# A change to a kernel

A Trainium2 kernel in raw Bass. Each change is traced through the code before it is run; then its result is given, and at the end why.

## The inputs

From the reference program:

~~~python
kernel_name = 'mk_seq_preln_d1_jaxref_r4_4bebd8'
~~~

The reference program's inputs, by name, type and shape:

~~~text
L0_attn_x: float32 [4, 2048, 256]
L0_attn_Wq: float32 [256, 128]
L0_attn_bq: float32 [128]
L0_attn_Wk: float32 [256, 128]
L0_attn_bk: float32 [128]
L0_attn_Wv: float32 [256, 128]
L0_attn_bv: float32 [128]
L0_attn_Wa: float32 [256, 1]
L0_attn_ba: float32 [1]
L0_attn_Wb: float32 [256, 1]
L0_attn_bb: float32 [1]
L0_attn_Wg: float32 [256, 128]
L0_attn_bg: float32 [128]
L0_attn_Wo: float32 [128, 256]
L0_attn_bo: float32 [256]
L0_ffn_gamma_x: float32 [256]
L0_ffn_gamma_slot: float32 [256]
L0_ffn_slot_embeds: float32 [8, 128, 256]
L0_ffn_w1: float32 [256, 1024]
L0_ffn_w2: float32 [1024, 256]
~~~

## The kernel

This version passes the check below. Parts that the changes do not touch are left out, as marked.

~~~python
import math
from contextlib import ExitStack
import concourse.bass as bass
import numpy as np
from concourse import mybir
F32 = mybir.dt.float32
F16 = mybir.dt.float16
ALU = mybir.AluOpType
ACT = mybir.ActivationFunctionType
AX = mybir.AxisListType
P = 128
B = 4
T = 2048
D = 256
C = 128
KD = D // P
NCH = T // P
KVW = 2 * C + 2
# ... lines 19 to 30 left out
WSCALE = 64.0
ESHIFT = 12 * math.log(2)
PARTS3 = ((0, 0), (0, 1), (1, 0))
BS = 16
# ... lines 35 to 41 stand in the diff
CONSTW = C_EYE + BS
def constants():
    s, t = np.arange(P)[:, None], np.arange(P)[None, :]
# ... lines 45 to 50 left out
def attention(nc, io, x1_dram, X_dram, M_dram, ident_m, ident16, seT, w1s, w2s, XT0):
    held = []
    with ExitStack() as ctx:
        def sb(name, shape, dt=F32):
            return ctx.enter_context(nc.sbuf_tensor(name, shape, dt))
# ... lines 56 to 63 left out
        wqg = sb("wqg", [P, KD, 2 * C])
        wkv2 = [sb(f"wkv_{n}", [P, KD, KVW], F16) for n in "hl"]
        wqg2 = [sb(f"wqg_{n}", [P, KD, 2 * C], F16) for n in "hl"]
        wo = sb("wo", [P, D])
        bkv = sb("bkv", [P, KVW])
        bq = sb("bq", [P, 1])
        bg = sb("bg", [P, 1])
# ... lines 71 to 86 left out
        qT = two("qT", [P, B, P])
        qTg = two("qTg", [P, B, P])
        gateT = two("gateT", [P, B, P])
        ab = sb("ab", [P, B, 2])
        db = sb("db", [P, B, P])
        junk = sb("junk", [P, B, C])
        kn2 = sb("kn2", [P, B])
        krn = sb("krn", [P, B])
        kh = two("kh", [P, B, C])
        khd = two("khd", [P, B, C])
# ... lines 97 to 108 left out
        X0 = sb("X0", [P, B, C])
        S = sb("S", [P, B, C])
        R = sb("R", [P, B, C])
        U = sb("U", [P, B, C])
# ... lines 113 to 140 left out
        bank = [ctx.enter_context(nc.psum_tensor(f"a_bank{n}", [P, 512], F32)) for n in range(8)]
        by_batch = [k[:, :].rearrange("p (b t) -> p b t", b=B) for k in bank]
# ... lines 143 to 151 left out
        (stats_ok, mv_ok, rstd_a, rstd_ok, shift_ok, xn_ok, xnT_ps, xhT_ok, xlT_ok, kv_ps, kv_ok, kn_ok,
         krn_a, krn_ok, kh_ok, ab_ok, q_ps, q_ok, gate_ps, gate_ok, alpha_ps, db_ok, gam_ok, gbc_ok, kT_ps, kT_ok,
         kk_ps, M_ok, kTg_ok, qTg_ok, khd_ok, moff_ok, xres_ok) = map(sem, (
             "stats_ok mv_ok rstd_a rstd_ok shift_ok xn_ok xnT_ps xhT_ok xlT_ok kv_ps kv_ok kn_ok "
             "krn_a krn_ok kh_ok ab_ok q_ps q_ok gate_ps gate_ok alpha_ps db_ok gam_ok gbc_ok kT_ps kT_ok "
             "kk_ps M_ok kTg_ok qTg_ok khd_ok moff_ok xres_ok").split())
        (M_out, Mrep_in, tmp_ok, col_ok, base_ok, Z0_ok, ZT_ps, ZT_ok, P1T_ps, P1T_ok, Z_ps, Z_ok) = map(sem, (
            "M_out Mrep_in tmp_ok col_ok base_ok Z0_ok ZT_ps ZT_ok P1T_ps P1T_ok Z_ps Z_ok").split())
        (kr_ps, rt_ps, X0_ok, S_ok, U_ps, U_ok, UT_ps, UT_ok, R_ps, R_ok, sc_ps, PT_ok, OT_ps, OT_ok, y_ps, x1_ok,
         x1_out, stats2_ok, mv2_ok, guard_ok, var2_ok, rvar_ok, shift2_a, shift2_ok, xf_ok, Xh_ok, Xl_ok,
         X_out) = map(sem, (
             "kr_ps rt_ps X0_ok S_ok U_ps U_ok UT_ps UT_ok R_ps R_ok sc_ps PT_ok OT_ps OT_ok y_ps x1_ok "
# ... lines 164 to 166 left out
             "ident_in XT0_in mix_in sq_ok sn_g srn_ok gxs_ok slg_ok slh_ok sll_ok "
             "w1g_ok w1h_ok w2h_ok seT_ps seT_ok").split())
        N_CONSTS = 13 * 16
# ... lines 170 to 187 stand in the diff
            return v if isinstance(v, int) else eng.snap(eng.to_reg(v))
        def x_arrived(c, q):
            return 8 * (c - q) + 16
# ... lines 191 to 193 left out
        def _(sp):
            def load(c, q):
                if later(c, 2):
                    n = value(sp, c - 1)
                    sp.wait_ge(xn_ok, n)
                    sp.wait_ge(xres_ok, n)
                sp.dma_start(x[q][:, :, :], io["L0_attn_x"][:, bass.ds(c * P, P), :].rearrange("b p d -> p b d"))\
                    .then_inc(x_in[q], 16)
            def blocks_out(c):
                sp.wait_ge(M_ok, c + 1)
                for e in range(NBK):
                    sp.dma_start(M_dram[e],
                                 M[e * BS:(e + 1) * BS, :, e * BS:(e + 1) * BS]).then_inc(M_out, 16)
            def blocks_in(c):
                out, used = value(sp, 16 * NBK * (c + 1)), value(sp, c)
                sp.wait_ge(M_out, out)
                if later(c, 1):
# ... lines 211 to 217 stand in the diff
                    .then_inc(x1_out, 16)
            def store_high(c):
                n = value(sp, c + 1)
# ... lines 221 to 235 left out
            load(0, 0)
            sp.dma_start(const[:, C_ID:C_ID + P], io["const"][:, C_ID:C_ID + P]).then_inc(ident_in, 16)
            for dst, src in (
                (wkv[:, :, 0:C], io["L0_attn_Wk"].rearrange("(k p) n -> p k n", p=P)),
                (wkv[:, :, C:2 * C], io["L0_attn_Wv"].rearrange("(k p) n -> p k n", p=P)),
                (wkv[:, :, 2 * C:2 * C + 1], io["L0_attn_Wa"].rearrange("(k p) n -> p k n", p=P)),
                (wkv[:, :, 2 * C + 1:], io["L0_attn_Wb"].rearrange("(k p) n -> p k n", p=P)),
# ... lines 243 to 246 left out
            load(1, 1)
            for dst, src in (
                (slots_in, io["L0_ffn_slot_embeds"].rearrange("e p d -> p e d")),
                (gx[:, :], bcast(io["L0_ffn_gamma_x"], D)),
                (gs[:, :], bcast(io["L0_ffn_gamma_slot"], D)),
                (gx_col[:, :], io["L0_ffn_gamma_x"].rearrange("(k p) -> p k", p=P)),
                (w1_in, io["L0_ffn_w1"].rearrange("(k p) n -> p k n", p=P)),
# ... lines 254 to 267 stand in the diff
                    store_high(i)
                if local:
# ... lines 270 to 276 stand in the diff
        def _(pool):
            pool.dma_start(bq[:, :], io["L0_attn_bq"].rearrange("(p n) -> p n", n=1),
                           allow_slow_non_contiguous=True).then_inc(cols_in, 16)
            pool.dma_start(bg[:, :], io["L0_attn_bg"].rearrange("(p n) -> p n", n=1),
# ... lines 281 to 287 left out
            def norm(c):
                n = c + 1
                pool.wait_ge(mv_ok, n)
                if later(c, 1):
                    pool.wait_ge(xn_ok, c)
                pool.tensor_tensor(rstd[:, :], mv[:, :, 1], ln_eps[:, :], ALU.add)
                pool.tensor_tensor(shift[:, :], pool_zeros[:, :], mv[:, :, 0], ALU.subtract).then_inc(rstd_a, 1)
                pool.wait_ge(rstd_a, n)
                pool.tensor_tensor(rstd[:, :], rstd[:, :], neg_half[:, :], ALU.pow).then_inc(rstd_ok, 1)
                pool.wait_ge(rstd_ok, n)
                pool.tensor_tensor(shift[:, :], shift[:, :], rstd[:, :], ALU.mult).then_inc(shift_ok, 1)
            def residual(c, q):
                pool.wait_ge(x_in[q], x_arrived(c, q))
                if isinstance(c, int) and c == 0:
                    pool.wait_ge(consts_in, N_CONSTS)
                if later(c, 2):
                    pool.wait_ge(x1_ok, c)
                pool.tensor_tensor(xres[q][:, :, :], x[q][:, :, :], over_batches(bo[:, :], D), ALU.add)\
                    .then_inc(xres_ok, 1)
            def key_norms(c):
                n = value(pool, c + 1)
                pool.wait_ge(pool_consts, 1)
                pool.wait_ge(kn_ok, n)
                pool.tensor_scalar(krn[:, :], kn2[:, :], NORM_EPS2, None, ALU.max).then_inc(krn_a, 1)
                pool.wait_ge(krn_a, n)
                pool.tensor_tensor(krn[:, :], krn[:, :], neg_half[:, :], ALU.pow).then_inc(krn_ok, 1)
            def spread_beta(c):
                pool.wait_ge(ab_ok, c + 1)
                if later(c, 1):
# ... lines 317 to 323 left out
            def decayed_queries(c, q):
                pool.wait_ge(q_ok, c + 1)
                pool.tensor_tensor(qTg[q][:, :, :], qT[q][:, :, :], gbc[q][:, :, :], ALU.mult).then_inc(qTg_ok, 1)
# ... lines 327 to 331 left out
            def spread_blocks(c, q):
                pool.wait_ge(base_ok, c + 1)
                pool.tensor_tensor(
                    Z[q][:, :, :].rearrange("p b (e t) -> p b e t", t=BS),
                    Zc[:, :, :].rearrange("p b (a t) -> p b a t", a=1).broadcast_to([P, B, NBK, BS]),
                    const[:, C_BLOCK:C_BLOCK + P].rearrange("p (a e t) -> p a e t", a=1, t=BS)
                    .broadcast_to([P, B, NBK, BS]), ALU.mult).then_inc(Z0_ok, 1)
            def output_norm(c):
                n = c + 1
                pool.wait_ge(var2_ok, n)
                pool.tensor_tensor(rvar[:, :], var2[:, :], neg_half[:, :], ALU.pow)
# ... lines 343 to 362 stand in the diff
                    cut(e, q, 1)
                    cut(e, q, 2)
                if isinstance(i, int) and i == -1:
# ... lines 366 to 369 left out
            steps(pool, step)
        @block.vector
        def _(dve):
# ... lines 373 to 377 left out
            def statistics_in(c, q, b):
                if b == 0:
                    n = value(dve, x_arrived(c, q))
                    dve.wait_ge(dve_consts, 1)
                    dve.wait_ge(x_in[q], n)
                last = dve.bn_stats(stats[:, b, :], x[q][:, b, :])
                if b == B - 1:
                    last.then_inc(stats_ok, 1)
            def moments_in(c, b):
                if b == 0:
                    n = value(dve, c + 1)
                    dve.wait_ge(dve_consts, 1)
                    dve.wait_ge(stats_ok, n)
                    if later(c, 1):
                        m = value(dve, c)
                        dve.wait_ge(dve_consts, 1)
                        dve.wait_ge(shift_ok, m)
                last = dve.bn_aggr(mv[:, b, :], stats[:, b, :])
                if b == B - 1:
                    last.then_inc(mv_ok, 1)
            def turned_low(c, h):
                dve.wait_ge(xhT_ok, 2 * c + 1 + h)
                hs = slice(2 * h, 2 * h + 2)
# ... lines 401 to 407 stand in the diff
                dve.wait_ge(alpha_ps, c + 1)
                dve.wait_ge(db_ok, c + 1)
                for b in range(B):
                    last = dve.tensor_tensor_scan(gamb[q][:, b, :], by_batch[7][:, b, :], db[:, b, :], 0.0,
                                                  ALU.mult, ALU.add)
                last.then_inc(gam_ok, 1)
            def decays_from_start(c, q):
                for b in range(B):
                    last = dve.tensor_tensor_scan(gbc[q][:, b, :], by_batch[7][:, b, :], zeros[:, :], 1.0,
                                                  ALU.mult, ALU.add)
                last.then_inc(gbc_ok, 1)
            def system(c, q):
                dve.wait_ge(gam_ok, c + 1)
                dve.wait_ge(kk_ps, c + 1)
                if later(c, 1):
                    dve.wait_ge(moff_ok, NLV * c)
                    dve.wait_ge(M_out, 16 * NBK * c)
# ... lines 425 to 431 stand in the diff
                    col = Zc[:, :, s:s + 1].broadcast_to([P, B, BS - 1 - s])
                dve.tensor_tensor(tmp[:, :, s + 1:], Mrep[:, s, :, s + 1:], col, ALU.mult).then_inc(tmp_ok, 1)
            def column(c, s):
                dve.wait_ge(tmp_ok, s + 1)
                if s == 0:
                    if later(c, 1):
# ... lines 438 to 447 left out
            def doubling(c, q, n):
                l = LEVELS[n]
                dve.wait_ge(Z_ps, NLV * c + n + 1)
                Zr = side(Z[q][:, :, :].rearrange("p b t -> p (b t)"), l, 1)
                dve.tensor_tensor(Zr, Zr, packed(bank[3][:, 0:B * P // 2], l), ALU.subtract).then_inc(Z_ok, 1)
            def right_side(c, q):
                dve.wait_ge(kr_ps, c + 1)
                dve.tensor_tensor(X0[:, :, :], kvab[q][:, :, C:2 * C], by_batch[0], ALU.subtract).then_inc(X0_ok, 1)
            def next_state(c, q, b):
                if b == 0:
                    dve.wait_ge(R_ps, c + 1)
                last = dve.scalar_tensor_tensor(R[:, b, :], R[:, b, :], gbc[q][:, b, P - 1:P], by_batch[0][:, b, :],
                                                ALU.mult, ALU.add)
                if b == B - 1:
                    last.then_inc(R_ok, 1)
            def weights(c, q):
                dve.wait_ge(sc_ps, c + 1)
                dve.tensor_tensor(PT[:, :, :], by_batch[1], gamb[q][:, :, :], ALU.mult).then_inc(PT_ok, 1)
            def gated(c, q):
                dve.wait_ge(OT_ps, c + 1)
                dve.tensor_tensor(OT[:, :, :], by_batch[2], gateT[q][:, :, :], ALU.mult).then_inc(OT_ok, 1)
            def residual(c, q):
                dve.wait_ge(xres_ok, c + 1)
                dve.wait_ge(x1_out, 16 * c + 16)
                for h in range(2):
                    hs = slice(2 * h, 2 * h + 2)
                    dve.wait_ge(y_ps, 2 * c + h + 1)
                    last = dve.tensor_tensor(x1[:, hs, :], xres[q][:, hs, :],
                                             bank[h][:, :].rearrange("p (b d) -> p b d", b=2), ALU.add)
                last.then_inc(x1_ok, 1)
# ... lines 478 to 484 left out
            def moments(c):
                n = value(dve, c + 1)
                dve.wait_ge(dve_consts, 1)
                dve.wait_ge(stats2_ok, n)
                for b in range(B):
                    last = dve.bn_aggr(mv2[:, b, :], stats2[:, b, :])
                last.then_inc(mv2_ok, 1)
                dve.wait_ge(mv2_ok, n)
                dve.tensor_scalar(guard[:, :], mv2[:, :, 1], RMS_GUARD, RMS_GUARD * LN_EPS, ALU.mult, ALU.add)\
                    .then_inc(guard_ok, 1)
# ... lines 495 to 500 left out
            def mixture_weights(step):
                if step == 1:
# ... lines 503 to 505 left out
                    for k in range(KD):
                        last = dve.tensor_scalar(w1_g[:, k, :], w1_in[:, k, :], gx_col[:, k:k + 1], WSCALE,
                                                 ALU.mult, ALU.mult)
                    last.then_inc(w1g_ok, 1)
                elif step == 2:
                    dve.tensor_scalar(w2s[:, 0, :, :], w2_in, WSCALE, None, ALU.mult).then_inc(w2h_ok, 1)
                elif step == 3:
                    dve.wait_ge(w1g_ok, 1)
                    dve.tensor_copy(w1s[:, 0, :, :], w1_g).then_inc(w1h_ok, 1)
                elif step == 4:
                    dve.wait_ge(w2h_ok, 1)
                    dve.scalar_tensor_tensor(w2s[:, 1, :, :], w2_in, WSCALE, w2s[:, 0, :, :],
                                             ALU.mult, ALU.subtract)
                elif step == 5:
# ... lines 520 to 534 left out
            def prepare():
# ... lines 536 to 540 left out
                for w, w2 in ((wkv, wkv2), (wqg, wqg2)):
                    dve.tensor_scalar(w2[0][:, :, :], w[:, :, :], WSCALE, None, ALU.mult).then_inc(dve_consts, 1)
                for n, (w, w2) in enumerate(((wkv, wkv2), (wqg, wqg2))):
# ... lines 544 to 610 stand in the diff
                    mixture_weights(4)
                if state:
# ... lines 613 to 615 left out
                if double:
                    doubling(d, r, 2)
                if first:
                    mixture_weights(5)
            steps(dve, step)
        @block.scalar
        def _(act):
            for dst, src in (
                (wqg[:, :, 0:C], io["L0_attn_Wq"].rearrange("(k p) n -> p k n", p=P)),
                (wqg[:, :, C:], io["L0_attn_Wg"].rearrange("(k p) n -> p k n", p=P)),
                (bkv[:, 0:C], bcast(io["L0_attn_bk"], C)),
                (bkv[:, C:2 * C], bcast(io["L0_attn_bv"], C)),
                (bkv[:, 2 * C:2 * C + 1], bcast(io["L0_attn_ba"], 1)),
                (bkv[:, 2 * C + 1:], bcast(io["L0_attn_bb"], 1)),
# ... lines 630 to 637 left out
            act.activation(table[:, :], zeros[:, 0:1], ACT.Sigmoid)
            def normalise(c, q):
                act.wait_ge(shift_ok, c + 1)
                for b in range(B):
                    last = act.activation(xn[:, b, :], x[q][:, b, :], ACT.Identity, bias=shift[:, b:b + 1],
                                          scale=rstd[:, b:b + 1])
                last.then_inc(xn_ok, 1)
            def turned_x(c, h):
                act.wait_ge(xnT_ps, 2 * c + 1 + h)
                act.copy(xhT[:, :, 2 * h:2 * h + 2, :], bank[5 + h][:, :].rearrange("p (k b t) -> p k b t", k=KD, b=2))\
                    .then_inc(xhT_ok, 1)
            def key_norms(c, q):
                act.wait_ge(kv_ok, B * (c + 1))
                for b in range(B):
                    last = act.activation(junk[:, b, :], kvab[q][:, b, 0:C], ACT.Square, accum_out=kn2[:, b:b + 1])
                last.then_inc(kn_ok, 1)
                if later(c, 1):
                    act.wait_ge(gam_ok, c)
# ... lines 656 to 662 stand in the diff
                for b in range(B):
# ... lines 664 to 671 stand in the diff
                if later(c, 1):
                    act.wait_ge(kTg_ok, c)
                act.copy(kT[:, :, :], by_batch[5]).then_inc(kT_ok, 1)
            def decayed(c, q):
                act.wait_ge(kh_ok, c + 1)
                act.wait_ge(gam_ok, c + 1)
                for b in range(B):
                    last = act.activation(khd[q][:, b, :], kh[q][:, b, :], ACT.Identity,
                                          scale=gamb[q][:, b, P - 1:P])
                last.then_inc(khd_ok, 1)
            def turned_Z(c, n):
                l = LEVELS[n]
                act.wait_ge(ZT_ps, NLV * c + n + 1)
                act.copy(packed(ZT[:, :], l), side(bank[3][:, :], l, 0)).then_inc(ZT_ok, 1)
            def products(c, n):
                l = LEVELS[n]
                act.wait_ge(P1T_ps, NLV * c + n + 1)
                act.copy(side(P1T[:, n, :], l, 0), packed(bank[4][:, 0:B * P // 2], l)).then_inc(P1T_ok, 1)
            def turned_state(c):
                act.wait_ge(rt_ps, c + 1)
                act.copy(S[:, :, :], by_batch[1]).then_inc(S_ok, 1)
            def updates(c):
                act.wait_ge(U_ps, c + 1)
                act.copy(U[:, :, :], by_batch[2]).then_inc(U_ok, 1)
            def turned_updates(c):
                act.wait_ge(UT_ps, c + 1)
                act.copy(UT[:, :, :], by_batch[2]).then_inc(UT_ok, 1)
            def normalised(c):
                act.wait_ge(shift2_ok, c + 1)
                act.wait_ge(Xl_ok, c + 1)
                for b in range(B):
                    last = act.activation(xf[:, b, :], x1[:, b, :], ACT.Identity, bias=shift2[:, b:b + 1],
                                          scale=rvar[:, b:b + 1])
# ... lines 705 to 714 left out
            def turned_slots(es):
                for e in es:
                    act.wait_ge(seT_ps, e + 1)
# ... lines 718 to 762 stand in the diff
                    slot_norms()
            steps(act, step)
            act.wait_ge(x1_out, 16 * NCH + 16)
            act.wait_ge(X_out, 32 * NCH + 32)
        @block.tensor
        def _(pe):
# ... lines 769 to 771 left out
            def turn_x(c, h):
                pe.wait_ge(xn_ok, c + 1)
                if later(c, 1):
                    pe.wait_ge((kT_ok, M_ok)[h], c)
                for k in range(KD):
                    for b in range(2):
                        at = (k * 2 + b) * P
# ... lines 779 to 789 stand in the diff
                    for sx, sw in PARTS3:
                        last = pe.matmul(bank[KV_BANK[b]][:, 0:KVW], xT[sx][:, k, b, :], wkv2[sw][:, k, :],
# ... lines 792 to 812 stand in the diff
                    last = pe.transpose(by_batch[7][:, b, :], ab[:, b, 0:1].broadcast_to([P, P]), ident)
# ... lines 814 to 826 stand in the diff
            def turn_Z(c, q, n):
                if n == 0:
                    pe.wait_ge(Z0_ok, c + 1)
                if n > 0 or later(c, 1):
                    pe.wait_ge(Z_ok, NLV * c + n)
                for b in range(B):
                    last = pe.transpose(by_batch[3][:, b, :], Z[q][:, b, :], ident)
                last.then_inc(ZT_ps, 1)
            def products(c, q, n):
                pe.wait_ge(ZT_ok, NLV * c + n + 1)
                pe.wait_ge(moff_ok, NLV * c + n + 1)
                for b in range(B):
                    bs = slice(b * P // 2, (b + 1) * P // 2)
                    last = pe.matmul(bank[4][:, bs], moff[q][:, n, b, :], ZT[:, bs], start=True, stop=True)
                last.then_inc(P1T_ps, 1)
            def doubling(c, q, n):
                l = LEVELS[n]
                pe.wait_ge(P1T_ok, NLV * c + n + 1)
                for b in range(B):
                    last = pe.matmul(packed(bank[3][:, b * P // 2:(b + 1) * P // 2], l),
                                     P1T[:, n, b * P:(b + 1) * P], side(Z[q][:, b, :], l, 1), start=True, stop=True)
                last.then_inc(Z_ps, 1)
            def recall(c, q):
                pe.wait_ge(kTg_ok, c + 1)
                pe.wait_ge(x1_ok, c + 1)
                pe.wait_ge(R_ok, c + 1)
# ... lines 853 to 858 stand in the diff
            def updates(c, q):
                pe.wait_ge(Z_ok, NLV * (c + 1))
                pe.wait_ge(X0_ok, c + 1)
                for b in range(B):
                    last = pe.matmul(by_batch[2][:, b, :], Z[q][:, b, :], X0[:, b, :], start=True, stop=True)
                last.then_inc(U_ps, 1)
            def turn_updates(c):
                pe.wait_ge(U_ok, c + 1)
                for b in range(B):
                    last = pe.transpose(by_batch[2][:, b, :], U[:, b, :], ident)
                last.then_inc(UT_ps, 1)
            def next_state(c, q):
                pe.wait_ge(khd_ok, c + 1)
                for b in range(B):
                    last = pe.matmul(by_batch[0][:, b, :], khd[q][:, b, :], U[:, b, :], start=True, stop=True)
                last.then_inc(R_ps, 1)
            def scores(c, q):
                pe.wait_ge(UT_ok, c + 1)
                pe.wait_ge(S_ok, c + 1)
                for b in range(B):
                    last = pe.matmul(by_batch[1][:, b, :], UT[:, b, :], qT[q][:, b, :], start=True, stop=True)
                last.then_inc(sc_ps, 1)
            def heads(c, q):
                pe.wait_ge(qTg_ok, c + 1)
                pe.wait_ge(PT_ok, c + 1)
                for b in range(B):
                    pe.matmul(by_batch[2][:, b, :], S[:, b, :], qTg[q][:, b, :], start=True, stop=False)
                    last = pe.matmul(by_batch[2][:, b, :], kh[q][:, b, :], PT[:, b, :], start=False, stop=True)
                last.then_inc(OT_ps, 1)
            def outputs(c, last_one):
                pe.wait_ge(OT_ok, c + 1)
                if not last_one:
                    pe.wait_ge(R_ok, c + 2)
                for h in range(2):
                    for b in range(2):
                        last = pe.matmul(bank[h][:, b * D:(b + 1) * D], OT[:, 2 * h + b, :], wo[:, :],
                                         start=True, stop=True)
                    last.then_inc(y_ps, 1)
            def turn_slots(es):
                pe.wait_ge(sll_ok, 1)
                pe.wait_ge(dve_consts, 2)
                for e in es:
                    if e >= 4:
                        pe.wait_ge(seT_ok, e - 3)
                    half16 = bank[4 + e % 4][:, 0:256].bitcast(F16)
                    for s, part in enumerate((sp_h, sp_l)):
                        for k in range(KD):
# ... lines 906 to 912 stand in the diff
                if isinstance(i, int) and i == -2:
                    pe.wait_ge(dve_consts, 6)
# ... lines 915 to 969 stand in the diff
        work.close()
        with nc.Block() as clearing:
# ... lines 972 to 991 left out
def moe(nc, x1_dram, X_dram, ident, seT, w1s, w2s, XT, out):
    with ExitStack() as ctx:
        def sb(name, shape, dt=F32):
            return ctx.enter_context(nc.sbuf_tensor("m_" + name, shape, dt))
        def two(name, shape, dt=F32):
            return [sb(f"{name}{p}", shape, dt) for p in range(2)]
        def sem(name):
            return ctx.enter_context(nc.semaphore("m_" + name))
# ... lines 1000 to 1051 left out
        HB = NT // 2
        block = ctx.enter_context(nc.Block())
        @block.sync
        def _(sp):
# ... lines 1056 to 1062 left out
            def load_X(b):
                sp.wait_ge(pc, 1)
                with sp.Fori(0, NT) as j:
# ... lines 1066 to 1069 left out
            def results(b):
                with sp.Fori(0, HB) as h:
                    n = sp.snap(b * HB + h + 1)
# ... lines 1073 to 1082 left out
            with sp.Fori(0, B - 1) as b:
                sp.wait_ge(cT_ps, 2 * b + 2)
                load_XT(b + 1)
                done = sp.snap(sp.to_reg((2 * b + 2) * HB + 2))
                sp.wait_ge(pc, 1)
                sp.wait_ge(B_ps[1], done)
# ... lines 1089 to 1094 left out
        def _(pool):
# ... lines 1096 to 1099 left out
            pool.memset(Ph[:, :, D:], WSCALE)
            pool.memset(Pl[:, :, D:], 0.0).then_inc(pc, 1)
        @block.vector
        def _(dve):
# ... lines 1104 to 1109 left out
            with dve.Fori(0, B) as b:
                nb = dve.snap(b + 1)
# ... lines 1112 to 1163 left out
                with dve.Fori(0, NT // 4) as g:
# ... lines 1165 to 1173 left out
                with dve.Fori(0, NT // 4 - 2) as g:
# ... lines 1175 to 1181 left out
                for v in range(2):
# ... lines 1183 to 1191 left out
                    with dve.Fori(0, 2) as g:
# ... lines 1193 to 1232 left out
                with dve.Fori(0, HB - 1) as h:
# ... lines 1234 to 1239 left out
        def _(act):
# ... lines 1241 to 1244 left out
            with act.Fori(0, B) as b:
                nb = act.snap(b + 1)
                def logits_out(z, g, t):
                    n = act.snap((2 * b + z) * HB + 2 * g + t // 2 + 1)
# ... lines 1249 to 1255 left out
                def exps(v, g, t):
# ... lines 1257 to 1260 left out
                    act.activation(E[t % 4][:, :], Dm[p][:, :], ACT.Exp, bias=eshift[:, 0:1]).then_inc(E_ok[p], 1)
# ... lines 1262 to 1270 left out
                def hidden(v, f):
# ... lines 1272 to 1274 left out
                    act.activation(hf[f % 4][:, :], up[f % 2], ACT.Gelu, scale=1.0 / WSCALE)\
# ... lines 1276 to 1289 left out
                def weights(h, p):
                    n = act.snap(b * HB + h + 1)
                    act.wait_ge(pc, 1)
                    act.wait_ge(tp_ps[p], n)
                    act.activation(Ec[p][:, :], L[:, bass.ds(2 * h + p, 1), :].rearrange("q a n -> q (a n)"),
                                   ACT.Exp, bias=nrm[:, bass.ds(2 * h + p, 1)]).then_inc(Ec_ok[p], 1)
# ... lines 1296 to 1299 left out
                with act.Fori(0, NT // 4) as g:
# ... lines 1301 to 1306 left out
                with act.Fori(0, NT // 4 - 2) as g:
# ... lines 1308 to 1315 left out
                for v in range(2):
# ... lines 1317 to 1326 left out
                    with act.Fori(0, loops) as g:
# ... lines 1328 to 1345 left out
                with act.Fori(0, HB - 1) as h:
# ... lines 1347 to 1351 left out
        def _(pe):
# ... lines 1353 to 1356 left out
            with pe.Fori(0, B) as b:
                nb = pe.snap(b + 1)
# ... lines 1359 to 1386 left out
                with pe.Fori(0, NT // 4 - 1) as g:
# ... lines 1388 to 1396 left out
                with pe.Fori(0, NT // 4 - 1) as g:
# ... lines 1398 to 1419 left out
                def hidden(v):
                    s = 2 * b + v
                    pe.wait_ge(sTl_ok, s + 1)
                    for f in range(NF):
# ... lines 1424 to 1426 left out
                        for k in range(KD):
                            for sw, ss in PARTS3:
                                last = pe.matmul(up[f % 2], w1s[:, sw, k, f * P:(f + 1) * P], sT[ss][:, k, :],
# ... lines 1430 to 1432 left out
                def processed(v):
                    s = 2 * b + v
                    for q in range(QS):
                        pe.wait_ge(Pl_ok[q % 2], s * (QS // 2) + q // 2 + 1)
                        c = 0
                        for f in range(NF):
                            if q == 0:
                                pe.wait_ge(hl_ok[f % 2], s * (NF // 2) + f // 2 + 3)
                            for sh, sw in PARTS3:
                                last = pe.matmul(down[q % 2], hT[sh][:, f, q * P:(q + 1) * P], w2s[:, sw, f, :],
# ... lines 1443 to 1464 left out
                arrived = pe.snap(pe.to_reg(32 * NT * nb))
# ... lines 1466 to 1471 left out
                with pe.Fori(0, NT // 4 - 2) as g:
# ... lines 1473 to 1481 left out
                with pe.Fori(0, NT // 4 - 2) as g:
# ... lines 1483 to 1495 left out
                cut_to = pe.snap(pe.to_reg(nb * QS + 1))
# ... lines 1497 to 1499 left out
                with pe.Fori(0, HB - 1) as h:
# ... lines 1501 to 1505 left out
def build(nc, io, out):
    with ExitStack() as ctx:
        x1_dram = nc.dram_tensor("x1_dram", (B, T, D), F32, kind="Internal").ap()
        M_dram = nc.dram_tensor("M_dram", (NBK, BS, B, BS), F32, kind="Internal").ap()
        X_dram = nc.dram_tensor("X_dram", (2, B, T, D), F16, kind="Internal").ap()
        def sb(name, shape, dt=F32):
            return ctx.enter_context(nc.sbuf_tensor(name, shape, dt))
# ... lines 1513 to 1538 left out
~~~

## The check

Each version is built for the chip and then run in the instruction-level simulator with its race detector on. The run must end, and the outputs must be finite and agree with the reference within bounds. A version can fail by a data race, a semaphore race, a deadlock, NaN or inf, wrong values, a read of memory that it has not written, or a refusal by the build. The simulator fills memory that was never written with NaN and refuses most reads of bytes that still belong to an earlier tile.

## Change 1, to the kernel above

~~~diff
--- before.py
+++ after.py
@@ -35,7 +35,6 @@
 NBK = P // BS
 LEVELS = (4, 5, 6)
 NLV = len(LEVELS)
-KV_ORDER = (0, 1, 3, 2)
 KV_BANK = (7, 5, 6, 7)
 C_ID, C_BLOCK, C_MASK = 0, P, 2 * P
 C_EYE = P * (2 + NLV)
@@ -170,18 +169,17 @@
         N_MIX = 6 * 16
         work = ExitStack()
         block = work.enter_context(nc.Block())
-        KV_AT = {b: n for n, b in enumerate(KV_ORDER)}
-        def steps(eng, step, peeled=0):
-            step(-2, 0, False, False, True)
-            step(-1, 1, False, True, True)
-            looped = NCH // 2 - 1 - peeled
-            with eng.Fori(0, looped) as j:
+        def steps(eng, step):
+            step(-3, 1, False, False, False, True)
+            step(-2, 0, False, False, True, True)
+            step(-1, 1, False, True, True, True)
+            with eng.Fori(0, NCH // 2 - 2) as j:
                 for q in range(2):
-                    step(eng.snap(2 * j + q), q, True, True, True)
-            for i in range(2 * looped, NCH - 2):
-                step(i, i % 2, True, True, True)
-            step(NCH - 2, 0, True, True, False)
-            step(NCH - 1, 1, True, False, False)
+                    step(eng.snap(2 * j + q), q, True, True, True, True)
+            step(NCH - 4, 0, True, True, True, True)
+            step(NCH - 3, 1, True, True, True, False)
+            step(NCH - 2, 0, True, True, False, False)
+            step(NCH - 1, 1, True, False, False, False)
         def later(c, first):
             return not isinstance(c, int) or c >= first
         def value(eng, v):
@@ -211,7 +209,7 @@
                     sp.wait_ge(base_ok, used)
                 sp.dma_start(Mrep[:, :, :, :].rearrange("p s b t -> p (s b t)"),
                              M_dram.rearrange("e (a s) b t -> e a (s b t)", a=1).broadcast_to([NBK, BS, BS * B * BS]))\
-                    .then_inc(Mrep_in, 16 * NBK)
+                    .then_inc(Mrep_in, 16)
             def store_x1(c):
                 sp.wait_ge(x1_ok, c + 2)
                 sp.dma_start(x1_dram[:, bass.ds(c * P, P), :].rearrange("b p d -> p b d"), x1[:, :, :])\
@@ -254,14 +252,14 @@
                 (w2_in, io["L0_ffn_w2"].rearrange("(f p) n -> p f n", p=P)),
             ):
                 sp.dma_start(dst, src, allow_slow_non_contiguous=True).then_inc(mix_in, 16)
-            def step(i, q, state, double, local):
+            def step(i, q, state, double, local, norm):
                 if isinstance(i, int) and i == NCH - 1:
                     sp.wait_ge(slg_ok, 1)
                     load_XT0(0, NCH - 1)
-                if local and (not isinstance(i, int) or -1 <= i < NCH - 3):
-                    load(i + 3, 1 - q)
                 if state:
                     store_x1(i)
+                if local and (not isinstance(i, int) or i + 4 < NCH):
+                    load(i + 4, q)
                 if local:
                     blocks_out(i + 2)
                 if state:
@@ -270,7 +268,7 @@
                     blocks_in(i + 2)
                 if state:
                     store_low(i)
-            steps(sp, step, peeled=1)
+            steps(sp, step)
             load_XT0(NCH - 1, NCH)
             sp.wait_ge(XT0_in, 64)
         @block.gpsimd
@@ -343,20 +341,20 @@
                 pool.tensor_tensor(shift2[:, :], pool_zeros[:, :], mv2[:, :, 0], ALU.subtract).then_inc(shift2_a, 1)
                 pool.wait_ge(shift2_a, n)
                 pool.tensor_tensor(shift2[:, :], shift2[:, :], rvar[:, :], ALU.mult).then_inc(shift2_ok, 1)
-            def step(i, q, state, double, local):
-                c, d, e = i, i + 1, i + 2
+            def step(i, q, state, double, local, normal):
+                c, d, e, f = i, i + 1, i + 2, i + 3
                 r = 1 - q
-                if local:
-                    norm(e)
+                if normal:
+                    norm(f)
                 if double:
                     spread_blocks(d, r)
                 if local:
                     key_norms(e)
-                if state:
-                    output_norm(c)
-                if local:
                     spread_beta(e)
                     residual(e, q)
+                if state:
+                    output_norm(c)
+                if local:
                     cut(e, q, 0)
                     decayed_keys(e, q)
                     decayed_queries(e, q)
@@ -401,7 +399,7 @@
                 dve.tensor_tensor(xlT[:, :, hs, :], bank[5 + h][:, :].rearrange("p (k b t) -> p k b t", k=KD, b=2),
                                   xhT[:, :, hs, :], ALU.subtract).then_inc(xlT_ok, 1)
             def biases(c, q, b):
-                dve.wait_ge(kv_ps, B * c + KV_AT[b] + 1)
+                dve.wait_ge(kv_ps, B * c + b + 1)
                 dve.scalar_tensor_tensor(kvab[q][:, b, :], bank[KV_BANK[b]][:, 0:KVW], 1.0 / WSCALE, bkv[:, :],
                                          ALU.mult, ALU.add).then_inc(kv_ok, 1)
             def decays(c, q):
@@ -425,7 +423,7 @@
                 dve.tensor_tensor(M[:, :, :], by_batch[6], gamb[q][:, :, :], ALU.mult).then_inc(M_ok, 1)
             def product(c, s):
                 if s == 0:
-                    dve.wait_ge(Mrep_in, 16 * NBK * (c + 1))
+                    dve.wait_ge(Mrep_in, 16 * (c + 1))
                     col = const[:, C_EYE:C_EYE + 1].rearrange("p (a t) -> p a t", a=1).broadcast_to([P, B, BS - 1])
                 else:
                     dve.wait_ge(col_ok, s)
@@ -544,67 +542,72 @@
                     dve.wait_ge(dve_consts, 3 + n)
                     dve.scalar_tensor_tensor(w2[1][:, :, :], w[:, :, :], WSCALE, w2[0][:, :, :],
                                              ALU.mult, ALU.subtract).then_inc(dve_consts, 1)
-            def step(i, q, state, double, local):
-                c, d, e = i, i + 1, i + 2
+            def step(i, q, state, double, local, norm):
+                c, d, e, f = i, i + 1, i + 2, i + 3
                 r = 1 - q
                 first = isinstance(i, int) and i == -1
                 last = isinstance(i, int) and i == NCH - 2
                 ends = isinstance(i, int) and i == NCH - 1
+                if isinstance(i, int) and i == -2:
+                    prepare()
                 if state:
                     right_side(c, q)
+                if local:
+                    turned_low(e, 0)
+                    turned_low(e, 1)
                 for s in range(BS - 1):
                     if double:
                         product(d, s)
-                    if local and s < B:
-                        statistics_in(e, q, s)
-                    if state and s == 8:
+                    if norm and s < 2:
+                        statistics_in(f, r, 2 * s)
+                    if norm and 2 <= s < 4:
+                        moments_in(f, 2 * s - 4)
+                    if local and s == 4:
+                        biases(e, q, 0)
+                    if local and s == 6:
+                        biases(e, q, 1)
+                    if state and s == 10:
                         weights(c, q)
-                    if state and 9 <= s < 9 + B and not ends:
-                        next_state(c, q, s - 9)
+                    if state and s >= 12 and not ends:
+                        next_state(c, q, s - 12)
                     if double:
                         column(d, s)
-                    if local and s in (4, 5):
-                        moments_in(e, 2 * (s - 4))
-                        moments_in(e, 2 * (s - 4) + 1)
-                if state:
-                    gated(c, q)
+                    if norm and s < 2:
+                        statistics_in(f, r, 2 * s + 1)
+                    if norm and 2 <= s < 4:
+                        moments_in(f, 2 * s - 3)
+                    if local and s == 8:
+                        biases(e, q, 2)
                 if double:
                     columns_done(d)
-                if isinstance(i, int) and i == -2:
-                    prepare()
-                if local:
-                    turned_low(e, 0)
-                    turned_low(e, 1)
+                if state and not ends:
+                    next_state(c, q, B - 1)
+                if local:
+                    biases(e, q, 3)
+                if state:
+                    gated(c, q)
                 if last:
                     slots_scaled()
-                if state:
-                    residual(c, q)
-                if local:
-                    biases(e, q, KV_ORDER[0])
-                    biases(e, q, KV_ORDER[1])
                 if first:
                     mixture_weights(1)
                 if state:
+                    residual(c, q)
                     statistics(c)
-                if local:
-                    biases(e, q, KV_ORDER[2])
+                    moments(c)
                 if double:
                     doubling(d, r, 0)
-                if state:
-                    moments(c)
-                if local:
-                    biases(e, q, KV_ORDER[3])
                 if state:
                     variance(c)
                 if first:
                     mixture_weights(2)
                 if last:
                     slots_high()
+                if local:
+                    decays(e, q)
+                    system(e, q)
                 if double:
                     doubling(d, r, 1)
                 if local:
-                    decays(e, q)
-                    system(e, q)
                     decays_from_start(e, q)
                 if first:
                     mixture_weights(3)
@@ -656,7 +659,7 @@
                 act.activation(ab[:, :, :], kvab[q][:, :, 2 * C:], ACT.Sigmoid).then_inc(ab_ok, 1)
             def queries(c, q):
                 act.wait_ge(q_ps, c + 1)
-                act.activation(qT[q][:, :, :], by_batch[5], ACT.Identity, bias=bq[:, 0:1], scale=1.0 / WSCALE)\
+                act.activation(qT[q][:, :, :], by_batch[6], ACT.Identity, bias=bq[:, 0:1], scale=1.0 / WSCALE)\
                     .then_inc(q_ok, 1)
             def keys(c, q):
                 act.wait_ge(krn_ok, c + 1)
@@ -664,8 +667,10 @@
                     last = act.activation(kh[q][:, b, :], kvab[q][:, b, 0:C], ACT.Identity, scale=krn[:, b:b + 1])
                 last.then_inc(kh_ok, 1)
             def gates(c, q):
+                if later(c, 2):
+                    act.wait_ge(OT_ok, c - 1)
                 act.wait_ge(gate_ps, c + 1)
-                act.activation(gateT[q][:, :, :], by_batch[6], ACT.Sigmoid, bias=bg[:, 0:1], scale=1.0 / WSCALE)\
+                act.activation(gateT[q][:, :, :], by_batch[5], ACT.Sigmoid, bias=bg[:, 0:1], scale=1.0 / WSCALE)\
                     .then_inc(gate_ok, 1)
             def turned_keys(c):
                 act.wait_ge(kT_ps, c + 1)
@@ -718,45 +723,47 @@
                     act.copy(seT[:, :, :, e * P:(e + 1) * P].rearrange("q s k n -> q (s k) n"),
                              bank[4 + e % 4][:, 0:256].bitcast(F16).rearrange("q (s n) -> q s n", n=P))\
                         .then_inc(seT_ok, 1)
-            def step(i, q, state, double, local):
-                c, d, e = i, i + 1, i + 2
+            def step(i, q, state, double, local, norm):
+                c, d, e, f = i, i + 1, i + 2, i + 3
+                r = 1 - q
                 first = isinstance(i, int) and i == -1
                 last = isinstance(i, int) and i == NCH - 1
-                if state:
+                if local:
+                    turned_x(e, 0)
+                    turned_x(e, 1)
+                if state:
+                    updates(c)
                     turned_state(c)
-                    updates(c)
                     if last:
                         turned_slots((0, 1))
                     turned_updates(c)
                     if last:
                         turned_slots((2, 3, 4, 5, 6, 7))
                 if local:
-                    normalise(e, q)
-                    turned_x(e, 0)
-                    turned_x(e, 1)
+                    key_norms(e, q)
                 if double:
                     turned_Z(d, 0)
+                if local:
+                    gates(e, q)
+                if double:
                     products(d, 0)
                 if local:
-                    key_norms(e, q)
+                    keys(e, q)
+                    queries(e, q)
+                    turned_keys(e)
                 if double:
                     turned_Z(d, 1)
-                if local:
-                    queries(e, q)
-                    keys(e, q)
-                if double:
                     products(d, 1)
                 if state:
                     normalised(c)
-                if local:
-                    gates(e, q)
-                    turned_keys(e)
                 if double:
                     turned_Z(d, 2)
                 if state:
                     high_part(c)
                 if double:
                     products(d, 2)
+                if norm:
+                    normalise(f, r)
                 if local:
                     decayed(e, q)
                 if first:
@@ -779,11 +786,11 @@
                         last = pe.transpose(bank[5 + h][:, at:at + P], xn[:, 2 * h + b, k * P:(k + 1) * P], ident)
                 last.then_inc(xnT_ps, 1)
             def keys_values(c, b):
-                pe.wait_ge(xlT_ok, 2 * c + 1 + (b // 2 if b != 1 else 0))
+                pe.wait_ge(xlT_ok, 2 * c + 1 + b // 2)
                 if b == 0 and later(c, 1):
                     pe.wait_ge(gbc_ok, c)
                 if b == 3:
-                    pe.wait_ge(kv_ok, B * c + KV_AT[0] + 1)
+                    pe.wait_ge(kv_ok, B * c + 1)
                 xT = (xhT, xlT)
                 n = 0
                 for k in range(KD):
@@ -792,21 +799,21 @@
                                          start=(n == 0), stop=(n == 3 * KD - 1))
                         n += 1
                 last.then_inc(kv_ps, 1)
-            def features(c, h, freed, done):
-                pe.wait_ge(kv_ok, B * c + KV_AT[freed] + 1)
+            def features(c, h, into, done):
+                pe.wait_ge(kv_ok, B * c + into - 3)
                 xT = (xhT, xlT)
                 n = 0
                 for k in range(KD):
                     for sx, sw in PARTS3:
-                        last = pe.matmul(bank[5 + h][:, :], wqg2[sw][:, k, h * C:(h + 1) * C],
+                        last = pe.matmul(bank[into][:, :], wqg2[sw][:, k, h * C:(h + 1) * C],
                                          xT[sx][:, k].rearrange("p b t -> p (b t)"),
                                          start=(n == 0), stop=(n == 3 * KD - 1))
                         n += 1
                 last.then_inc(done, 1)
             def queries(c):
-                features(c, 0, 1, q_ps)
+                features(c, 0, 6, q_ps)
             def gates(c):
-                features(c, 1, 2, gate_ps)
+                features(c, 1, 5, gate_ps)
             def spread_alpha(c):
                 pe.wait_ge(ab_ok, c + 1)
                 for b in range(B):
@@ -814,13 +821,13 @@
                 last.then_inc(alpha_ps, 1)
             def turn_keys(c, q):
                 pe.wait_ge(kh_ok, c + 1)
-                pe.wait_ge(q_ok, c + 1)
+                pe.wait_ge(gate_ok, c + 1)
                 for b in range(B):
                     last = pe.transpose(by_batch[5][:, b, :], kh[q][:, b, :], ident)
                 last.then_inc(kT_ps, 1)
             def system(c):
                 pe.wait_ge(kT_ok, c + 1)
-                pe.wait_ge(gate_ok, c + 1)
+                pe.wait_ge(q_ok, c + 1)
                 for b in range(B):
                     last = pe.matmul(by_batch[6][:, b, :], kT[:, b, :], kT[:, b, :], start=True, stop=True)
                 last.then_inc(kk_ps, 1)
@@ -853,6 +860,7 @@
                 for b in range(B):
                     last = pe.matmul(by_batch[0][:, b, :], kTg[q][:, b, :], R[:, b, :], start=True, stop=True)
                 last.then_inc(kr_ps, 1)
+            def turn_state(c):
                 for b in range(B):
                     last = pe.transpose(by_batch[1][:, b, :], R[:, b, :], ident)
                 last.then_inc(rt_ps, 1)
@@ -906,7 +914,7 @@
                             at = (s * KD + k) * P
                             last = pe.transpose(half16[:, at:at + P], part[:, e, k * P:(k + 1) * P], ident16[:, :])
                     last.then_inc(seT_ps, 1)
-            def step(i, q, state, double, local):
+            def step(i, q, state, double, local, norm):
                 c, d, e = i, i + 1, i + 2
                 r = 1 - q
                 last = isinstance(i, int) and i == NCH - 1
@@ -915,55 +923,56 @@
                     pe.wait_ge(consts_in, N_CONSTS)
                 if state:
                     recall(c, q)
+                if local:
+                    turn_x(e, 0)
+                    turn_x(e, 1)
+                if state:
+                    turn_state(c)
                     updates(c, q)
                     if last:
                         turn_slots((0, 1))
+                if local:
+                    keys_values(e, 0)
+                if state:
                     turn_updates(c)
                     if last:
                         turn_slots((2, 3, 4, 5))
-                    else:
-                        next_state(c, q)
+                if local:
+                    keys_values(e, 1)
+                    keys_values(e, 2)
+                if state:
                     scores(c, q)
                     if last:
                         turn_slots((6, 7))
+                    else:
+                        next_state(c, q)
+                if local:
+                    keys_values(e, 3)
+                if state:
                     heads(c, q)
                 if local:
-                    turn_x(e, 0)
-                    turn_x(e, 1)
-                if state:
-                    outputs(c, last)
-                if local:
-                    keys_values(e, KV_ORDER[0])
+                    gates(e)
                 if double:
                     turn_Z(d, r, 0)
-                if local:
-                    keys_values(e, KV_ORDER[1])
+                if state:
+                    outputs(c, last)
                 if double:
                     products(d, r, 0)
                 if local:
-                    keys_values(e, KV_ORDER[2])
+                    queries(e)
                 if double:
                     doubling(d, r, 0)
-                if local:
-                    queries(e)
-                if double:
-                    turn_Z(d, r, 1)
-                if local:
-                    keys_values(e, KV_ORDER[3])
-                if double:
-                    products(d, r, 1)
-                if local:
-                    gates(e)
-                if double:
-                    doubling(d, r, 1)
                 if local:
                     turn_keys(e, q)
                     spread_alpha(e)
                 if double:
-                    turn_Z(d, r, 2)
+                    turn_Z(d, r, 1)
                 if local:
                     system(e)
                 if double:
+                    products(d, r, 1)
+                    doubling(d, r, 1)
+                    turn_Z(d, r, 2)
                     products(d, r, 2)
                     doubling(d, r, 2)
             steps(pe, step)
~~~

### Trace

1. Hunks in order.
- `KV_ORDER`/`KV_AT` go, so batches run 0,1,2,3.
- `steps` gains a `norm` stage: a new step -3, then `Fori(0, NCH // 2 - 2)`, then four peeled steps.
- `Mrep_in` counts 16 per chunk.
- sp: `load(i + 4, q)` follows `store_x1`.
- pool: `norm(f)`, with `residual(e)` and `spread_beta(e)` before `output_norm`.
- DVE: `kv_ps` target, `Mrep_in` target, `prepare` moved to the head of -2, and the column loop refilled.
- act: queries read bank 6, gates bank 5, a new `OT_ok` wait, and a new order with `normalise(f, r)`.
- PE: bank waits, `features(..., into, ...)`, `turn_keys`/`system` waits swapped, `turn_state` split off, new order.

2. Step ranges. NCH = 16. The loop has 6 trips, so i = 0..11; the peeled steps are 12, 13, 14 and 15. `norm` is true for i = -3..12, giving f = 0..15. `local` is true for -2..13, giving e = 0..15. `double` gives d = 0..15 and `state` c = 0..15. Each chunk passes each stage once. Parity: at i = -3, q = 1, so f = 0 uses r = 0; at i = 0, f = 3 uses r = 1. The indices close.

3. Loads. Chunks 0 and 1 are loaded up front. i = -2 loads 2 into x[0], i = -1 loads 3 into x[1], and i = 11 loads 15 into x[1]; at 12, `i + 4 < NCH` fails. Targets `8 * (c - q) + 16` are 16 for chunk 0, 32 for 2 and 128 for 15 (q = 1), matching eight loads per slot. Can load(i+4) overwrite a live x[q]? It waits `xn_ok` and `xres_ok` at i+3, so chunk e has been normalised and added. Its statistics precede that through mv_ok and shift_ok. Closed.

4. Start-up. Step -3 on DVE runs `statistics_in(0, 0, ...)`, which waits `dve_consts` 1, while `prepare` comes only at -2. The before-version also reached that wait ahead of `prepare`, in the column loop at -2, on the same queue. So the first increment has to lie in the omitted set-up or elsewhere, ahead of it. Pool `norm(0)` then raises shift_ok and act `normalise(0)` raises xn_ok to 1. At -2, DVE runs `prepare`, which releases PE's `dve_consts` 6; PE turns x, act copies, DVE takes the low parts, and only then statistics of chunk 1. Pool's `norm(1)` waits for those and reaches `residual(0)`, which frees sp's load(2). No cycle.

5. Statistics order. s = 0 gives batches 0, 1; s = 1 gives 2, 3; moments at s = 2 give 0, 1 and at s = 3 give 2, 3. `bn_aggr` waits `stats_ok` at f+1, so the same-engine hazard named by the Trainium skill page on VectorE has its semaphore. mv is rewritten only after `shift_ok` ≥ f. rstd and shift are rewritten only after `xn_ok` ≥ f.

6. xn is single. Could `normalise(f)` overwrite chunk e's xn before PE turns it? Act passed `turned_x(e, 1)`, waiting xnT_ps = 2e+2, earlier in the step. PE has finished both halves. Closed; the next turn_x waits xn_ok.

7. Mrep_in. One DMA now adds 16, and `product(d, 0)` waits 16(d+1): 16 for chunk 0 and 256 for chunk 15. The Trainium skill page on DMA says the full 16 means all data landed. Only one refill is in flight, because the next one waits `base_ok`. M_out still uses 16·NBK on both sides.

8. Banks 5, 6, 7. turn_x half 0 waits kT_ok, which means bank 5 was read; half 1 waits M_ok for bank 6.
- keys_values 0 goes to bank 7 after gbc_ok.
- Batch 1 writes bank 5 after xlT_ok 2c+1, and batch 2 writes bank 6 after 2c+2.
- Batch 3 reuses bank 7 after kv_ok 4c+1.
- Gates into 5 wait kv_ok 4c+2, and queries into 6 wait 4c+3, matching the biases that read banks 5 and 6.
- turn_keys rewrites 5 after gate_ok; system rewrites 6 after q_ok.
- spread_alpha rewrites 7 after ab_ok, behind kv_ok 4c+4.

Act reads bank 6 for queries and 5 for gates, as written. No collision is left.

9. Banks 0, 1, 2. recall waits x1_ok, so the previous y halves have been read; turn_state follows it on PE. scores overwrites bank 1 after S_ok. next_state overwrites bank 0 after updates waited X0_ok. heads overwrites bank 2 after scores waited UT_ok. outputs writes 0 and 1 after R_ok c+2 and OT_ok; PT_ok was waited in heads. R is rewritten after R_ps, a later PE increment than turn_state; the skill page on TensorE says matmuls complete in program order.

10. Double buffers under the new act order.
- gateT[q] of e replaces that of c: `OT_ok, c - 1` with c = e is i+1, and gated(i) brings it there.
- kh[q] is read by heads(c): act `keys(e)` follows `gates(e)`, whose gate_ps comes after heads on PE.
- khd comes later still.
- qT and qTg sit behind q_ps, after scores and heads.
- kTg waits kT_ok, after recall.
- xres[q] waits x1_ok = i+2, produced by DVE residual(c).
- kvab[q]: right_side(c) reads it earlier on DVE and raises X0_ok, which PE updates(c) waits for ahead of keys_values(e, 0) and its kv_ps, and act's kh reads lie behind kr_ps through kTg_ok.

All are ordered.

11. Deadlock, middle trip i = 4 (c 4, d 5, e 6, f 7). DVE biases(6,0) at s=4 needs PE kv0, after recall, turn_x, turn_state and updates(4). updates needs X0_ok, already given, and Z_ok = 15 from step 3. biases 1 and 2 (s=6, 8) need kv1 and kv2, before scores; turn_updates in between needs only act `updates`, and act runs that before turned_state. weights at s=10 needs scores. next_state from s=12 needs R_ps, issued before kv3. biases 3 needs kv3 and gated needs heads. No DVE wait points behind itself.

12. Second half. PE turn_Z(5,0) needs Z0_ok from pool, which needs columns_done and norm(7), both fed already. outputs needs R_ok = 6, and DVE gives it before gated. Act turned_Z 0, gates and products 0 match PE gates, turn_Z, outputs and products. keys needs krn_ok, which pool gives before its wait on x1_ok. PE turn_keys and spread_alpha come before turn_Z 1, and turn_Z 1 needs DVE doubling 0, placed before variance and decays. DVE system needs PE system, which comes after turn_Z 1 and before products 1. DVE doubling 1 follows, then PE turn_Z 2. Pool residual(6) needs x1 of 4, and output_norm then needs var2_ok, which DVE gives before decays. Act normalise(7) needs only norm(7). No cycle.

13. next_state split. s = 12, 13, 14 gives b = 0, 1, 2, then b = 3 after columns_done carries R_ok; b = 0 made the R_ps wait. Step 15 skips it through `ends`, and PE skips its half through `last`.

14. Last step. turn_slots 4 and 5 need seT_ok 1 and 2, given by act before turned_updates, whose UT_ps PE raised before slots 2–5. No cycle. Slot buffers lie in omitted lines; the printed lines show no new overlap.

15. Forecast. The riskiest new accesses are act's earlier writes of kh[q] and gateT[q]; the gate_ps wait behind heads and `act.wait_ge(OT_ok, c - 1)` close them. Everything printed closes. What remains is aliasing or register limits in omitted lines. A pass is expected.

Verdict before the run: it passes the check (chance of passing: 85 in 100).

### Result

The version passed the check.

## Why change 1 passed

A near version failed with a data race:

~~~text
RaceCondition: Single-core race (core 0)
WRITE(gateT_0_) without proper synchronization with prior op READ(gateT_0_) which is DVE instruction #154, but this WRITE is only synchronized with DVE instructions through #153.
Prior Instruction I-878 : DVE TensorTensor wait:S[a_OT_ps]>=R[DVE_tmp_741] out=[dt.float32@OT_set:[[512, 128], [1, 512]]] in=[dt.float32@a_bank2_set:[[512, 128], [1, 512]], dt.float32@gateT_0__set:[[512, 128], [1, 512]]] op=AluOpType.mult  update:S[a_OT_ok]++1
[cut]
~~~

From that version to this one:

~~~diff
--- before.py
+++ after.py
@@ -668,4 +668,6 @@
                 last.then_inc(kh_ok, 1)
             def gates(c, q):
+                if later(c, 2):
+                    act.wait_ge(OT_ok, c - 1)
                 act.wait_ge(gate_ps, c + 1)
                 act.activation(gateT[q][:, :, :], by_batch[5], ACT.Sigmoid, bias=bg[:, 0:1], scale=1.0 / WSCALE)\
~~~

The place most easily broken is the reuse of `gateT[q]`. In step i, `gates(e, q)` on the ScalarE queue writes the buffer that `gated(c, q)` on VectorE reads, with e = c + 2. The old order ran `normalised(c)` before `gates`. Its wait on `shift2_ok` follows `moments(c)` and `variance(c)`, which VectorE runs after `gated(c)`.

The new order puts `gates` ahead of `normalised`. What then remains is `gate_ps`, which shows that `heads(c)` is done, not that VectorE has read the gate, and `key_norms(e, q)`, which waits `kv_ok` up to `B * (e + 1)`. The last `biases` stands directly before `gated` in VectorE's order.

The near version's message fits. The write is ordered through VectorE #153, while the unordered read #154 is a multiply of `a_bank2` by `gateT_0_` that raises `a_OT_ok`. That #153 is that last bias is likely; the message does not name it.

`act.wait_ge(OT_ok, c - 1)` closes the gap. For chunk 2 it asks for 1, for chunk 15 for 14, in each case exactly `gated` of two chunks earlier. It makes no cycle, since `gated(i)` needs nothing that ScalarE issues from `gates(i + 2)` onwards.

The deciding rule, that a buffer which another engine reads may be rewritten only after a semaphore orders that engine's last read, comes from the message and the code.

On a chip. No chip run of this version is shown, and a pass in the simulator leaves that open.

The trace in hindsight. The forecast was right. Step 10 decided it: it found that `OT_ok, c - 1` with c = e is i + 1, so `gated(i)` has finished, and step 15 names that line as one of the two waits that close the riskiest writes. The recounts hold: six loop trips, `Mrep_in` 16 to 256, `kv_ok` 4c + 2 and 4c + 3, `Z_ok` 15 and `R_ok` 6 at i = 4.

Step 4 left the first `dve_consts` increment to omitted lines, and step 12 took `columns_done` to feed pool's wait on `base_ok` though its body is omitted. The pass settles both for the simulator, as it does the aliasing and register doubts of step 15.

To carry over. When a reorder on one engine moves a write of a double-buffered operand ahead of a wait, check whether that wait was also what ordered the write after the other engine's last read. A semaphore for that reader's input, such as the matmul before it, does not show that the read is done.
